# A change to a kernel

A Trainium2 kernel in raw Bass. Each change is traced through the code before it is run; then its result is given, and at the end why.

## The inputs

From the reference program:

~~~python
kernel_name = 'mk_conv_preact_d1_conv_nchw128_r4_14a504'
_drawn_inputs = setup_inputs
def setup_inputs(seed: int=0):
    np.random.seed(seed)
    _w = jnp.asarray
    def _rec_inputs():
        import jax
        import jax.numpy as jnp
        _gk = jax.random.key(seed)
        x = -0.0003957 + 1 * jax.random.normal(jax.random.fold_in(_gk, 1), (32, 32, 56, 56), jnp.float32)
        return x
    x = _rec_inputs()
    def _L0_conv_setup():
        import jax, jax.numpy as jnp
        import numpy as np
        DILATED_KS = (7, 7)
        SCALING = 1.0
        GROUPS = 1
        STRIDE = (1, 1)
        PADDING = (3, 3)
        def construct_kernel(weight, P):
            Hk, Wk = DILATED_KS
            lim_h, lim_w = (Hk // 2, Wk // 2)
            O, Cg, K = weight.shape
            ph = jnp.clip(P[0] * SCALING, -lim_h, lim_h) + lim_h
            pw = jnp.clip(P[1] * SCALING, -lim_w, lim_w) + lim_w
            ih = jnp.floor(ph).astype(jnp.int32)
            iw = jnp.floor(pw).astype(jnp.int32)
            rh = ph - ih
            rw = pw - iw
            cidx = jnp.broadcast_to(jnp.arange(Cg)[:, None], (Cg, K))
            kern = jnp.zeros((O, Cg, Hk, Wk), dtype=weight.dtype)
            corners = [(0, 0, (1 - rh) * (1 - rw)), (0, 1, (1 - rh) * rw), (1, 0, rh * (1 - rw)), (1, 1, rh * rw)]
            for di, dj, frac in corners:
                kern = kern.at[:, cidx, ih + di, iw + dj].add(weight * frac[None], mode='drop')
            return kern
        key = jax.random.key(seed)
        k1, k2, k3, k4 = jax.random.split(key, 4)
        x = jax.random.normal(k1, (32, 32, 56, 56), dtype=jnp.float32)
        weight = jax.random.normal(k2, (32, 32, 9), dtype=jnp.float32) * 0.05
        P = jax.random.normal(k3, (2, 32, 9), dtype=jnp.float32)
        bias = jax.random.normal(k4, (32,), dtype=jnp.float32) * 0.05
        return {'x': x, 'weight': weight, 'P': P, 'bias': bias}
    _L0_conv_all = _L0_conv_setup()
    _L0_conv_in = {k: v for k, v in _L0_conv_all.items() if k in ('weight', 'P', 'bias')}
    del _L0_conv_all
    return {'x': x, 'L0_conv_weight': _L0_conv_in['weight'], 'L0_conv_P': _L0_conv_in['P'], 'L0_conv_bias': _L0_conv_in['bias']}
def setup_inputs(seed=0):
    import zlib
    import numpy as np
    out = dict(_drawn_inputs(seed))
    spreads = {}
    factors = {}
    for name, (base, spread) in spreads.items():
        noise = np.random.default_rng([zlib.crc32(name.encode()), seed]).standard_normal(out[name].shape)
        drawn = base * np.exp(spread * noise) if base else spread * noise
        out[name] = jnp.asarray(drawn.astype(out[name].dtype))
    for name, factor in factors.items():
        out[name] = (out[name] * factor).astype(out[name].dtype)
    return out
~~~

## The kernel

This version passes the check below. Parts that the changes do not touch are left out, as marked.

~~~python
import concourse.bass as bass
from concourse import mybir
from contextlib import ExitStack
BATCH, CH, SIDE = 32, 32, 56
TAPS = 7
POINTS = 9
GROUPS = 4
ROWS = SIDE // GROUPS
PER = 2
UNITS = BATCH // PER
PLANE = ROWS * SIDE
PAD = TAPS // 2
WPAD = 64
QW = SIDE // 4
QS = QW + 1
N = PER * ROWS * QW
SLOTS = ROWS + 1
XLINES = PER * SLOTS
HALF = 64
X_SCALE = 256.0
W_SCALE = 2048.0
EPS = 1e-5
RING = 4
# ... lines 24 to 26 left out
BATCHES = [(0, 1), (1, 2), (3, 1), (4, 2), (6, 1), (7, 2)]
# ... lines 28 to 30 left out
OUTS = 7
NEWTON = 5
DMA = 16
LOAD = PER * GROUPS * DMA
SHIFTS = GROUPS * DMA
CHUNKS = 3
CP = CH * CHUNKS
def build(nc, x, weight, P, bias, out):
# ... lines 39 to 43 left out
    AX = mybir.AxisListType
    ctx = ExitStack()
    with ctx:
        def sb(name, shape, dt):
            return ctx.enter_context(nc.sbuf_tensor(name, shape, dt))
        def ps(name, shape):
            return ctx.enter_context(nc.psum_tensor(name, shape, fp32))
        def sem(name):
            return ctx.enter_context(nc.semaphore(name))
        xraw = sb("xraw", [128, RING * PER, PLANE], fp32)
        junk = sb("junk", [128, 2, PER, PLANE], fp16)
        moments = sb("moments", [128, 2 * PER], fp32)
        ssq = moments[:, 0:PER]
        xsum = moments[:, PER:2 * PER]
        negmean = sb("negmean", [128, PER], fp32)
        var = sb("var", [128, PER], fp32)
        rinv = sb("rinv", [128, PER], fp32)
        rtmp = sb("rtmp", [128, PER], fp32)
        scale = sb("scale", [128, PER], fp32)
        offset = sb("offset", [128, PER], fp32)
        xn = sb("xn", [128, 2, 2, XLINES, WPAD // 2], fp32)
        d = sb("d", [128, 2, XLINES, WPAD // 2], fp32)
        e = sb("e", [128, 3, 2, XLINES, QS], fp32)
        xs = sb("xs", [128, 2, NS, 2, SLOTS, QS, PER], fp16)
        xb = sb("xb", [128, 2, NS, 2, SLOTS, QS, PER], fp16)
        m11 = sb("m11", [128, N], fp32)
        eo = sb("eo", [128, N, 2], fp32)
        part = sb("part", [128, 2, N, 2], fp32)
        result = sb("result", [128, 2, PER * PLANE], fp32)
        wnat = sb("wnat", [CH, CH * POINTS], fp32)
        pts = sb("pts", [CP, 2, CHUNKS], fp32)
        offs = sb("offs", [CP, 24], fp32)
# ... lines 76 to 82 stand in the diff
        kern = sb("kern", [128, 4, 2, 2, HALF], fp32)
        sums4 = sb("sums4", [128, 5, 2, 2, HALF], fp32)
        w = sb("w", [128, 2, NS, 2, 2, HALF], fp16)
        wmax = sb("wmax", [CH, 1], fp32)
        srow = sb("srow", [1, 5], fp32)
        scales = sb("scales", [128, 3], fp32)
        biascol = sb("biascol", [128, 1], fp32)
        ones = sb("ones", [1, 128], fp32)
        unused = sb("unused", [1, 1], fp32)
        zeros = sb("zeros", [128, 512], fp16)
        ps_eo = ps("ps_eo", [128, 2, 512])
        ps_x = ps("ps_x", [128, 2, 512])
        ps_y = ps("ps_y", [128, 2, 512])
        ps_s = ps("ps_s", [128, 512])
# ... lines 97 to 102 stand in the diff
        points_loaded = sem("points_loaded")
        bias_loaded = sem("bias_loaded")
        shifted = [[sem(f"shifted_{'even' if par == 0 else 'odd'}_{b}") for b in range(THIRDS)] for par in range(2)]
        sum_ready = sem("sum_ready")
        negmean_ready = sem("negmean_ready")
        ssq_ready = sem("ssq_ready")
        folded = sem("folded")
        var_ready = sem("var_ready")
        rinv_ready = sem("rinv_ready")
        newton = sem("newton")
# ... lines 113 to 115 left out
        hi_ready = sem("hi_ready")
        lo_ready = sem("lo_ready")
        conv_done = sem("conv_done")
        m11_ready = sem("m11_ready")
        seeded = sem("seeded")
# ... lines 121 to 127 stand in the diff
        zeros_built = sem("zeros_built")
        xn_zeroed = sem("xn_zeroed")
        ends_zeroed = sem("ends_zeroed")
# ... lines 131 to 135 left out
        wmax_ready = sem("wmax_ready")
        wmax_row = sem("wmax_row")
        srow_step = sem("srow_step")
        scales_in_psum = sem("scales_in_psum")
        scales_ready = sem("scales_ready")
        kern_in_psum = sem("kern_in_psum")
        kern_ready = sem("kern_ready")
        filt_summed = sem("filt_summed")
        whi_ready = sem("whi_ready")
        wlo_ready = sem("wlo_ready")
        marked = sem("marked")
        block = ctx.enter_context(nc.Block())
        def image(r, m):
            return xraw[:, r * PER + m, :]
# ... lines 150 to 157 stand in the diff
            return 2 * u + 2
        def put(queue, u, par, m, g):
            queue.dma_start(dram_rows(out, u, m, g),
# ... lines 161 to 168 stand in the diff
            return QS - 1 if STREAMS[s] in ((1, 1), (1, 2), (2, 1), (2, 2)) else QS
        def stream(s, par, count):
            i, j = STREAMS[s]
# ... lines 172 to 179 left out
        def both(ap, step):
            return bass.AP(tensor=ap.tensor, offset=ap.offset, ap=[ap.ap[0], [step, 2], *ap.ap[1:]])
        def bank(s):
            if s in (0, 3):
                return ps_s[:, 0:N]
            if s == 6:
                return ps_eo[:, 1, 0:N]
            return {1: ps_eo, 4: ps_x, 7: ps_y}[s - (s % 3 == 2)][:, (s % 3) - 1, 0:N]
        def pair_of(t):
            return t[:, :, 0:N].rearrange("p k n -> p n k")
# ... lines 190 to 193 left out
        def filters(n):
            if n == 0:
                return sums4[:, 4:5], slice(0, 1)
# ... lines 197 to 208 stand in the diff
        def _(sp):
            def load(u, r, groups=range(GROUPS)):
                for m in range(PER):
                    for g in groups:
                        fetch(sp, u, r, m, g)
            def store(u, par):
                sp.wait_ge(combined, OUTS * u + OUTS)
                for m in range(PER):
                    for g in range(GROUPS):
# ... lines 218 to 220 left out
            sp.dma_start(biascol[:, :], bias.rearrange("(a c b) -> a c b", a=1, b=1)
                         .broadcast_to([GROUPS, CH, 1])).then_inc(bias_loaded, DMA)
            load(2, 2)
            load(3, 3)
            with sp.Fori(0, UNITS // RING - 1) as it:
                for h in range(RING):
                    u = it * RING + h
                    sp.wait_ge(seeded, 2 * u + 2)
                    sp.wait_ge(last_group_normalised, NORMS * u + NORMS)
                    load(u + RING, h)
                    store(u, h % 2)
            for u in range(UNITS - RING, UNITS - 1):
                store(u, u % 2)
            last_store(sp, 0)
            for par in range(2):
                sp.wait_ge(stored[par], LOAD * (UNITS // 2))
        @block.scalar
        def _(act):
            for m in range(PER):
                for g in (2, 3):
                    fetch(act, 0, 0, m, g)
# ... lines 242 to 251 stand in the diff
                act.wait_ge(negmean_ready, u + 1)
                if not isinstance(u, int) or u > 0:
                    act.wait_ge(folded, var_fold(u - 1))
                for m in range(PER):
                    last = act.activation(junk[:, r % 2, m, :], image(r, m), ACT.Square, bias=negmean[:, m:m + 1],
                                          accum_out=ssq[:, m:m + 1])
                last.then_inc(ssq_ready, 1)
            def root(u):
                act.wait_ge(var_ready, u + 1)
                act.activation(rinv[:, :], var[:, :], ACT.Abs_reciprocal_sqrt).then_inc(rinv_ready, 1)
            def normalise(u, r, first=False):
                act.wait_ge(newton, NEWTON * (u + 1))
                if not first:
                    act.wait_ge(differenced, DIFFS * (u - 1))
                    act.wait_ge(hi_ready, NS * (u - 1))
                    act.wait_ge(lo_ready, NS * (u - 1))
                for m in range(PER):
                    act.activation(xn[0:96, r % 2, :, SLOTS * m + 1:SLOTS * m + 1 + ROWS, 1:1 + SIDE // 2],
                                   image(r, m)[0:96, :].rearrange("p (n w k) -> p k n w", n=ROWS, k=2),
                                   ACT.Identity, bias=offset[0:96, m:m + 1],
                                   scale=scale[0:96, m:m + 1]).then_inc(normalised, 1)
            def high(u, par, s, count, first=False):
                if s == 0:
                    act.wait_ge(normalised, NORMS * (u + 1))
                    act.wait_ge(last_group_normalised, NORMS * (u + 1))
                else:
                    act.wait_ge(differenced, DIFFS * u + {1: 1, 3: 2, 4: 3, 6: 2, 7: 4}[s])
                if not first:
                    act.wait_ge(conv_done, NS * (u - 2) + s + count)
                act.activation(halves(par, 0, s, count), stream(s, par, count), ACT.Copy).then_inc(hi_ready, count)
            def middle(u, first=False):
                act.wait_ge(conv_done, NS * u + 1)
                if not first:
                    act.wait_ge(combined, OUTS * (u - 1) + 1)
                act.activation(m11[:, :], bank(0), ACT.Identity, bias=biascol[:, 0:1],
# ... lines 287 to 293 stand in the diff
                act.activation(pair_of((ps_x, ps_y)[k]).rearrange("p (n m) k -> p m n k", m=PER), photo,
                               ACT.Copy, scale=scales[:, 2:3]).then_inc(seeded, 1)
            def step(u, h, nth, nxt, stats, early, first=False, second=False):
                a = 1 - h % 2
                if nxt:
                    high(u + 1, a, *BATCHES[0], first=first)
                    high(u + 1, a, *BATCHES[1], first=first)
                middle(u, first)
                seed(u, h, 0, first)
                if stats:
                    squares(u + 2, (h + 2) % RING)
                if nxt:
                    for batch in BATCHES[2:]:
                        high(u + 1, a, *batch, first=first)
                seed(u, h, 1, first)
                if stats:
                    root(u + 2)
                if early:
                    sums(u + 3, (h + 3) % RING, nth)
                if stats:
                    normalise(u + 2, (h + 2) % RING)
            sums(0, 0, 0)
            squares(0, 0)
# ... lines 317 to 345 stand in the diff
            for h in range(RING):
                u = UNITS - RING + h
                step(u, h, (u + 3) // RING, u + 1 < UNITS, u + 2 < UNITS, u + 3 < UNITS)
            last_store(act, 1)
        @block.vector
        def _(dve):
# ... lines 352 to 362 stand in the diff
                dve.wait_ge(normalised, NORMS * (u + 1))
                dve.wait_ge(last_group_normalised, NORMS * (u + 1))
                less(e[:, 1], xn[:, par, 0, :, 0:2 * QS:2], 2, xn[:, par, 0, :, 1:2 * QS:2])
            def differences(u, par):
                half = 2 * QS + 1
                dve.wait_ge(normalised, NORMS * (u + 1))
                dve.wait_ge(last_group_normalised, NORMS * (u + 1))
                if not isinstance(u, int) or u:
                    dve.wait_ge(lo_ready, NS * u)
                even = xn[:, par, 1, :, 0:half]
                before = bass.AP(tensor=even.tensor, offset=even.offset - 1, ap=even.ap)
                less(d[:, :, :, 0:half], before, 1, xn[:, par, 0, :, 0:half])
            def second_differences(u, i):
                dve.wait_ge(differenced, DIFFS * u + 2)
                less(e[:, i], d[:, i // 2, :, 0:2 * QS:2], 2, d[:, i // 2, :, 1:2 * QS:2])
            def low(u, par, s, count):
                dve.wait_ge(hi_ready, NS * u + s + count)
                dve.tensor_tensor(halves(par, 1, s, count), stream(s, par, count), halves(par, 0, s, count),
                                  ALU.subtract).then_inc(lo_ready, count)
            def add(o, psum, x):
                dve.scalar_tensor_tensor(o, psum, scales[:, 1:2], x, ALU.mult, ALU.add).then_inc(combined, 1)
            def twice(ap):
                return ap.unsqueeze(2).broadcast_to([128, N, 2])
            def outs_0(u):
                dve.wait_ge(conv_done, NS * u + 3)
                dve.wait_ge(m11_ready, u + 1)
                add(eo[:, :, :], pair_of(ps_eo), twice(m11[:, :]))
            def outs_1(u):
                dve.wait_ge(conv_done, NS * u + 4)
                dve.wait_ge(combined, OUTS * u + 1)
                add(part[:, 0], twice(bank(3)), eo[:, :, :])
            def outs_2(u, par, nth):
                dve.wait_ge(conv_done, NS * u + 6)
                dve.wait_ge(combined, OUTS * u + 2)
                dve.wait_ge(stored[par], LOAD * nth)
                for m in range(PER):
                    add(two_phases(result[:, par, PLANE * m:PLANE * (m + 1)], 0), pair_of(ps_x)[:, m::PER],
                        part[:, 0, m::PER])
            def outs_3(u):
                dve.wait_ge(conv_done, NS * u + 7)
                dve.wait_ge(combined, OUTS * u + 1)
                add(part[:, 1], twice(bank(6)), eo[:, :, :])
            def outs_4(u, par):
                dve.wait_ge(conv_done, NS * u + 9)
                dve.wait_ge(combined, OUTS * u + 5)
# ... lines 408 to 410 left out
            def step(u, h, nth, nxt, stats):
                a = 1 - h
                if nxt:
                    odd_differences(u + 1, a)
                    differences(u + 1, a)
                if not isinstance(u, int) or u:
                    outs_4(u - 1, a)
                if stats:
                    mean(u + 2)
                if nxt:
                    low(u + 1, a, *BATCHES[0])
                    low(u + 1, a, *BATCHES[1])
                    second_differences(u + 1, 0)
                    second_differences(u + 1, 2)
                outs_0(u)
                if nxt:
                    low(u + 1, a, *BATCHES[2])
                outs_1(u)
                if stats:
                    spread(u + 2)
                if nxt:
                    low(u + 1, a, *BATCHES[3])
                if nxt:
                    low(u + 1, a, *BATCHES[4])
                outs_2(u, h, nth)
                if nxt:
                    low(u + 1, a, *BATCHES[5])
                outs_3(u)
            dve.memset(zeros[:, :], 0.0).then_inc(zeros_built, 1)
# ... lines 440 to 442 left out
            dve.memset(ones[:, :], 1.0).then_inc(ones_built, 1)
            dve.memset(xn[:, :, :, :, 0:1], 0.0).then_inc(xn_zeroed, 1)
            dve.memset(xn[:, :, :, :, 1 + SIDE // 2:WPAD // 2], 0.0).then_inc(xn_zeroed, 1)
            for par in range(2):
                dve.memset(xn[:, par, :, ::SLOTS, 1:1 + SIDE // 2], 0.0).then_inc(xn_zeroed, 1)
                dve.memset(xn[96:128, par, :, ROWS::SLOTS, 1:1 + SIDE // 2], 0.0).then_inc(xn_zeroed, 1)
            dve.wait_ge(points_loaded, 2 * DMA)
# ... lines 450 to 452 left out
            for a, b, t in ((0, 16, 0), (16, 24, 1)):
                dve.scalar_tensor_tensor(hat[:, :, a:b], pts[:, t, :].unsqueeze(2).broadcast_to([CP, CHUNKS, b - a]),
                                         float(PAD), offs[:, a:b].unsqueeze(1).broadcast_to([CP, CHUNKS, b - a]),
                                         ALU.add, ALU.add).then_inc(hats, 1)
            dve.wait_ge(hats, 3)
            dve.scalar_tensor_tensor(hat[:, :, :], hat[:, :, :], -1.0, hat[:, :, :], ALU.mult, ALU.min
                                     ).then_inc(hats, 1)
            dve.wait_ge(hats, 4)
            dve.tensor_scalar(hat[:, :, :], hat[:, :, :], 1.0, 0.0, ALU.add, ALU.max).then_inc(hats, 1)
            dve.wait_ge(weights_loaded, DMA)
            dve.tensor_reduce(wmax[:, :], wnat[:, :], AX.X, ALU.max, apply_absolute_value=True
                              ).then_inc(wmax_ready, 1)
            dve.wait_ge(hats, 5)
# ... lines 466 to 480 stand in the diff
            dve.tensor_scalar(srow[:, 0:1].bitcast(i32), srow[:, 1:2].bitcast(i32), 0x7F800000, None,
                              ALU.bitwise_and).then_inc(srow_step, 1)
            dve.wait_ge(srow_step, 3)
            dve.reciprocal(srow[:, 1:2], srow[:, 0:1]).then_inc(srow_step, 1)
            dve.wait_ge(srow_step, 4)
            dve.tensor_scalar(srow[:, 2:3], srow[:, 1:2], W_SCALE, None, ALU.mult).then_inc(srow_step, 1)
            dve.tensor_scalar(srow[:, 3:4], srow[:, 0:1], 1.0 / (W_SCALE * X_SCALE), None,
                              ALU.mult).then_inc(srow_step, 1)
            dve.tensor_scalar(srow[:, 4:5], srow[:, 1:2], W_SCALE * X_SCALE, None, ALU.mult).then_inc(srow_step, 1)
# ... lines 490 to 501 stand in the diff
                dve.wait_ge(whi_ready, n + 1)
# ... lines 503 to 531 stand in the diff
            for h in range(4):
                u = UNITS - 4 + h
                step(u, u % 2, u // 2, u + 1 < UNITS, u + 2 < UNITS)
            outs_4(UNITS - 1, 1)
        @block.gpsimd
        def _(pool):
            for t in range(2):
                pool.dma_start(pts[:, t, :], P[t:t + 1].rearrange("t c (a k) -> (t c a) k", a=CHUNKS)
                               ).then_inc(points_loaded, DMA)
            pool.dma_start(wnat[:, :], weight.rearrange("o c k -> o (c k)")).then_inc(weights_loaded, DMA)
            pool.memset(ident[:, :], 0.0).then_inc(ident_built, 1)
            pool.wait_ge(ident_built, 1)
            pool.affine_select(out=ident[:, :], in_=ident[:, :], compare_op=ALU.not_equal, fill=1.0,
                               base=0, pattern=[[-1, CH]], channel_multiplier=1).then_inc(ident_built, 1)
# ... lines 546 to 549 left out
            for n in range(CHUNKS):
                pool.wait_ge(own_built, n + 1)
                pool.affine_select(out=own[:, :], in_=own[:, :], compare_op=ALU.not_equal, fill=1.0,
# ... lines 553 to 563 stand in the diff
            for b in range(THIRDS):
                pool.memset(xb[:, :, 3 * b + 2, 1, SLOTS - 1], 0.0).then_inc(ends_zeroed, 1)
            def shift(u, par, b):
                pool.wait_ge(hi_ready, NS * u + 3 * b + 3)
                pool.wait_ge(lo_ready, NS * u + 3 * b + 3)
                line = QS * PER
                run = 3 * 2 * SLOTS * line
                src = xs[:, par, 3 * b:3 * b + 3].rearrange("p s a n q m -> p (s a n q m)")
                dst = xb[:, par, 3 * b:3 * b + 3].rearrange("p s a n q m -> p (s a n q m)")
                for g in (0, 2, 1, 3):
                    past, k = divmod(WINDOW[g] + 2, GROUPS)
                    f = WINDOW.index(k)
                    pool.dma_start(dst[32 * g:32 * g + 32, 0:run - line * past],
                                   src[32 * f:32 * f + 32, line * past:run]).then_inc(shifted[par][b], DMA)
            def newton_step(u):
                k = NEWTON * u
                pool.wait_ge(rinv_ready, u + 1)
                pool.tensor_tensor(rtmp[:, :], rinv[:, :], rinv[:, :], ALU.mult).then_inc(newton, 1)
                pool.wait_ge(newton, k + 1)
                pool.tensor_tensor(rtmp[:, :], rtmp[:, :], var[:, :], ALU.mult).then_inc(newton, 1)
                pool.wait_ge(newton, k + 2)
                pool.tensor_scalar(rtmp[:, :], rtmp[:, :], -0.5 * X_SCALE, 1.5 * X_SCALE,
                                   ALU.mult, ALU.add).then_inc(newton, 1)
# ... lines 587 to 590 left out
                pool.tensor_tensor(scale[:, :], rtmp[:, :], rinv[:, :], ALU.mult).then_inc(newton, 1)
                pool.wait_ge(newton, k + 4)
                pool.wait_ge(negmean_ready, u + 1)
                pool.tensor_tensor(offset[:, :], scale[:, :], negmean[:, :], ALU.mult).then_inc(newton, 1)
            def normalise(u):
                newton_step(u)
                pool.wait_ge(newton, NEWTON * (u + 1))
                if u > 1:
                    pool.wait_ge(differenced, DIFFS * (u - 1))
                    pool.wait_ge(hi_ready, NS * (u - 1))
                    pool.wait_ge(lo_ready, NS * (u - 1))
                for m in range(PER):
                    pool.tensor_scalar(xn[96:128, u % 2, :, SLOTS * m:SLOTS * m + ROWS, 1:1 + SIDE // 2],
                                       image(u % RING, m)[96:128, :].rearrange("p (n w k) -> p k n w", n=ROWS, k=2),
                                       scale[96:128, m:m + 1], offset[96:128, m:m + 1], ALU.mult, ALU.add
                                       ).then_inc(last_group_normalised, 1)
            pool.wait_ge(ends_zeroed, THIRDS)
            pool.wait_ge(xn_zeroed, 6)
            normalise(0)
            for u in range(UNITS):
# ... lines 611 to 627 stand in the diff
            for k in range(CHUNKS):
# ... lines 629 to 638 stand in the diff
                pe.wait_ge(sum_ready, u + 1)
                pe.wait_ge(negmean_ready, u)
                fold_columns(PER, 2 * PER)
            def variance(u):
                pe.wait_ge(ssq_ready, u + 1)
                pe.wait_ge(var_ready, u)
                fold_columns(0, PER)
            pe.wait_ge(ones_built, 1)
# ... lines 647 to 672 stand in the diff
                pe.wait_ge(lo_ready, NS * u + s + 1)
                into = bank(s).rearrange("p (n q) -> p n q", n=ROWS)
                order = [(n, q, t) for n in range(3) for q in range(2 if s < NS - 1 else 1) for t in range(2)]
                fresh = s not in (4, 5, 7, 8)
                for c, (n, q, t) in enumerate(order):
                    if n == 2 and order[c - 1][0] == 1:
                        pe.wait_ge(wlo_ready, FILTER_OF[s])
                    wide = min(QW, width(s) - q)
                    for p, xs_or_xb in ((HALF, xs), (0, xb)):
                        if c == 0 and p == 0 and s % 3 == 0:
                            pe.wait_ge(shifted[par][s // 3], SHIFTS * (nth + 1))
                        moving = xs_or_xb[:, par, s, n % 2, t:t + ROWS, q:q + wide, :]
                        last = pe.matmul(into[p:p + HALF, :, 0:PER * wide], w[:, n // 2, s, q, t, :],
                                         moving.rearrange("p n q m -> p n (q m)"),
# ... lines 687 to 693 stand in the diff
                    if s == 2 and not first:
# ... lines 695 to 704 stand in the diff
                        pe.wait_ge(combined, OUTS * u + 1)
                    if s == 7:
# ... lines 707 to 713 stand in the diff
            for h in range(4):
                u = UNITS - 4 + h
                step(u, u % 2, u // 2, u + 2 < UNITS)
def kernel(**inputs):
# ... lines 718 to 726 left out
    args.append(nc.dram_tensor("out", (BATCH, CH, SIDE, SIDE), mybir.dt.float32, kind="ExternalOutput").ap())
# ... lines 728 to 730 left out
~~~

## The check

Each version is built for the chip and then run in the instruction-level simulator with its race detector on. The run must end, and the outputs must be finite and agree with the reference within bounds. A version can fail by a data race, a semaphore race, a deadlock, NaN or inf, wrong values, a read of memory that it has not written, or a refusal by the build. The simulator fills memory that was never written with NaN and refuses most reads of bytes that still belong to an earlier tile. The race detector takes semaphore waits and drains, with what follows from them, as order. Queue order serves between TensorE's matmuls and transposes, except in the row-tile case below; on another engine it does not order a compute instruction's write after an earlier compute instruction's read, whatever the distance. It also counts as data races, when nothing orders them, two engines on one PSUM bank and 32-partition quadrant, reads included; two matmuls from different row tiles of one tiling mode into one bank and quadrant; and two Pool instructions in which different Q7 cores both read or both write the same 16 partitions, the cores being counted from each operand's start partition. A wait on an engine's compute instruction covers its earlier compute instructions. Most reads of SBUF or PSUM bytes last written under another tensor's name are refused, padding included.

## Change 1, to the kernel above

~~~diff
--- before.py
+++ after.py
@@ -76,7 +76,6 @@
         hat = sb("hat", [CP, CHUNKS, 24], fp32)
         ident = sb("ident", [CH, CH], fp32)
         eye = sb("eye", [128, 128], fp32)
-        fold = sb("fold", [128, 128], fp32)
         own = sb("own", [CP, CH], fp32)
         diag = sb("diag", [CP, CHUNKS, 16, CH], fp32)
         cols = sb("cols", [CP, CHUNKS, 8, CH], fp32)
@@ -97,6 +96,7 @@
         ps_stat = ps("ps_stat", [128, 512])
         var_ps = ps_stat[:, 0:PER]
         mean_ps = ps_stat[:, PER:2 * PER]
+        first_image = sem("first_image")
         x_loaded = [sem(f"x_loaded_{r}") for r in range(RING)]
         stored = [sem("stored_even"), sem("stored_odd")]
         weights_loaded = sem("weights_loaded")
@@ -121,7 +121,6 @@
         combined = sem("combined")
         eye_built = sem("eye_built")
         own_built = sem("own_built")
-        fold_built = sem("fold_built")
         offs_built = sem("offs_built")
         ones_built = sem("ones_built")
         ident_built = sem("ident_built")
@@ -150,8 +149,11 @@
         def dram_rows(t, u, m, g):
             return t[bass.ds(u * PER + m, 1), :, GROUPS - 1 - g::GROUPS, :].rearrange("m c n w -> (m c) n w")
         def fetch(queue, u, r, m, g):
+            early = isinstance(u, int) and u == 0 and m == 0
             queue.dma_start(image(r, m)[32 * g:32 * g + 32, :].rearrange("c (n w) -> c n w", w=SIDE),
-                            dram_rows(x, u, m, g)).then_inc(x_loaded[r], DMA)
+                            dram_rows(x, u, m, g)).then_inc(first_image if early else x_loaded[r], DMA)
+        def loaded(r, nth):
+            return LOAD * nth + (LOAD // PER if r == 0 else LOAD)
         def mean_fold(u):
             return 2 * u + 1
         def var_fold(u):
@@ -161,8 +163,8 @@
                             result[32 * g:32 * g + 32, par, PLANE * m:PLANE * (m + 1)].rearrange(
                                 "c (n w) -> c n w", w=SIDE)).then_inc(stored[par], DMA)
         def last_store(queue, first):
-            queue.wait_ge(combined, OUTS * UNITS)
             for m in range(PER):
+                queue.wait_ge(combined, OUTS * UNITS - 1 + m)
                 for g in (first, first + 2):
                     put(queue, UNITS - 1, (UNITS - 1) % 2, m, g)
         def width(s):
@@ -197,12 +199,12 @@
             if n == 1:
                 return sums4[:, 0:2], slice(1, 3)
             if n == 2:
+                return sums4[:, 2:4], slice(3, 7, 3)
+            if n == 3:
                 return kern[:, 0::2], slice(4, 6)
-            if n == 3:
-                return sums4[:, 2:4], slice(3, 7, 3)
             return kern[:, 1::2], slice(7, 9)
         FILTER_STEPS = 5
-        FILTER_OF = (1, 2, 2, 4, 3, 3, 4, 5, 5)
+        FILTER_OF = (1, 2, 2, 3, 4, 4, 3, 5, 5)
         def flat(ap):
             return ap.rearrange("p s a b c -> p s (a b c)")
         @block.sync
@@ -242,10 +244,14 @@
             act.wait_ge(ones_built, 1)
             act.activation(unused[:, :], ones[:, 0:1], ACT.Abs_reciprocal_sqrt)
             def sums(u, r, nth):
-                act.wait_ge(x_loaded[r], LOAD * (nth + 1))
-                if not isinstance(u, int) or u > 0:
+                if isinstance(u, int) and u == 0:
+                    act.wait_ge(first_image, LOAD // PER)
+                else:
+                    act.wait_ge(x_loaded[r], loaded(r, nth))
                     act.wait_ge(folded, mean_fold(u - 1))
                 for m in range(PER):
+                    if m and isinstance(u, int) and u == 0:
+                        act.wait_ge(x_loaded[r], loaded(r, nth))
                     last = act.activation(junk[:, r % 2, m, :], image(r, m), ACT.Identity, accum_out=xsum[:, m:m + 1])
                 last.then_inc(sum_ready, 1)
             def squares(u, r):
@@ -287,7 +293,7 @@
                                scale=scales[:, 1:2]).then_inc(m11_ready, 1)
             def seed(u, r, k, first=False):
                 if first:
-                    act.wait_ge(marked, k + 1)
+                    act.wait_ge(marked, 1)
                 else:
                     act.wait_ge(combined, OUTS * (u - 1) + (4, 7)[k])
                 photo = xraw[:, PER * r:PER * (r + 1), :].rearrange("p m (n k) -> p m n k", k=4)[:, :, :, k::2]
@@ -317,29 +323,50 @@
             root(0)
             act.wait_ge(xn_zeroed, 6)
             normalise(0, 0, first=True)
+            def take_filters(t):
+                act.wait_ge(kern_in_psum, 2 * t + 2)
+                act.wait_ge(scales_ready, 1)
+                act.activation(kern[:, :, :, t, :].rearrange("p j q (r o) -> p r (j q) o", r=2),
+                               (ps_eo, ps_x)[t][:, :, 0:256].rearrange("p r (v o) -> p r v o", o=CH),
+                               ACT.Copy, scale=scales[:, 0:1]).then_inc(kern_ready, 1)
             def filter_high(n):
-                act.wait_ge(filt_summed, (3, 1, 0, 2, 0)[n])
+                act.wait_ge(filt_summed, (2, 1, 3, 0, 0)[n])
                 act.wait_ge(kern_ready, 2)
                 src, dst = filters(n)
                 act.activation(flat(w[:, 0, dst]), flat(src), ACT.Copy).then_inc(whi_ready, 1)
+            take_filters(0)
+            take_filters(1)
             act.wait_ge(edges_zeroed, 2)
             high(0, 0, *BATCHES[0], first=True)
+            high(0, 0, *BATCHES[1], first=True)
             filter_high(0)
             filter_high(1)
-            high(0, 0, *BATCHES[1], first=True)
             sums(1, 1, 0)
             filter_high(2)
+            high(0, 0, *BATCHES[2], first=True)
+            high(0, 0, *BATCHES[3], first=True)
+            squares(1, 1)
+            act.wait_ge(bias_loaded, DMA)
+            middle(0, first=True)
+            high(0, 0, *BATCHES[4], first=True)
             filter_high(3)
+            high(0, 0, *BATCHES[5], first=True)
+            seed(0, 0, 0, first=True)
+            root(1)
             filter_high(4)
-            for batch in BATCHES[2:]:
-                high(0, 0, *batch, first=True)
-            squares(1, 1)
-            root(1)
+            seed(0, 0, 1, first=True)
             sums(2, 2, 0)
             normalise(1, 1, first=True)
-            act.wait_ge(bias_loaded, DMA)
-            for h in range(RING):
-                step(h, h, (h + 3) // RING, True, True, True, first=h == 0)
+            high(1, 1, *BATCHES[0], first=True)
+            high(1, 1, *BATCHES[1], first=True)
+            squares(2, 2)
+            sums(3, 3, 0)
+            for batch in BATCHES[2:]:
+                high(1, 1, *batch, first=True)
+            root(2)
+            normalise(2, 2)
+            for h in range(1, RING):
+                step(h, h, (h + 3) // RING, True, True, True)
             with act.Fori(1, UNITS // RING - 1) as it:
                 for h in range(RING):
                     step(it * RING + h, h, it + (h + 3) // RING, True, True, True)
@@ -352,11 +379,12 @@
             def mean(u):
                 dve.wait_ge(folded, mean_fold(u))
                 dve.wait_ge(newton, NEWTON * u)
-                dve.tensor_copy(negmean[:, :], mean_ps).then_inc(negmean_ready, 1)
+                dve.tensor_scalar(negmean[:, :], mean_ps, -1.0 / (SIDE * SIDE), None, ALU.mult
+                                  ).then_inc(negmean_ready, 1)
             def spread(u):
                 dve.wait_ge(folded, var_fold(u))
                 dve.wait_ge(newton, NEWTON * u)
-                dve.tensor_scalar(var[:, :], var_ps, -1.0, EPS, ALU.mult, ALU.add).then_inc(var_ready, 1)
+                dve.tensor_scalar(var[:, :], var_ps, 1.0 / (SIDE * SIDE), EPS, ALU.mult, ALU.add).then_inc(var_ready, 1)
             def less(o, x0, shift, x1):
                 dve.tensor_tensor(o, both(x0, shift), both(x1, 0), ALU.subtract).then_inc(differenced, 1)
             def odd_differences(u, par):
@@ -466,15 +494,17 @@
             dve.wait_ge(own_built, 1 + CHUNKS)
             dve.wait_ge(weights_turned, 1)
             for k in range(CHUNKS):
+                if k == 1:
+                    mean(0)
                 dve.tensor_tensor(diag[:, k], hat[:, k, 0:16].unsqueeze(2).broadcast_to([CP, 16, CH]),
                                   own[:, :].unsqueeze(1).broadcast_to([CP, 16, CH]), ALU.mult
                                   ).then_inc(diag_ready, 1)
                 dve.tensor_tensor(cols[:, k], ps_s[0:CP, CH * k:CH * k + CH].unsqueeze(1).broadcast_to([CP, 8, CH]),
                                   hat[:, k, 16:24].unsqueeze(2).broadcast_to([CP, 8, CH]), ALU.mult
                                   ).then_inc(cols_ready, 1)
-            mean(0)
+            spread(0)
             dve.wait_ge(wmax_row, 1)
-            dve.tensor_reduce(srow[:, 0:1], ps_stat[0:1, 8:8 + CH], AX.X, ALU.max).then_inc(srow_step, 1)
+            dve.tensor_reduce(srow[:, 0:1], ps_y[0:1, 0, 0:CH], AX.X, ALU.max).then_inc(srow_step, 1)
             dve.wait_ge(srow_step, 1)
             dve.tensor_scalar(srow[:, 1:2], srow[:, 0:1], 2.0 ** -60, None, ALU.max).then_inc(srow_step, 1)
             dve.wait_ge(srow_step, 2)
@@ -490,12 +520,6 @@
             dve.wait_ge(scales_in_psum, 1)
             dve.tensor_copy(scales[:, :], ps_s[:, 128:131]).then_inc(scales_ready, 1)
             dve.wait_ge(scales_ready, 1)
-            spread(0)
-            for t, pair in enumerate((ps_eo, ps_x)):
-                dve.wait_ge(kern_in_psum, 2 * t + 2)
-                dve.tensor_scalar(kern[:, :, :, t, :].rearrange("p j q (r o) -> p r (j q) o", r=2),
-                                  pair[:, :, 0:256].rearrange("p r (v o) -> p r v o", o=CH),
-                                  scales[:, 0:1], None, ALU.mult).then_inc(kern_ready, 1)
             def filter_sum(n, o, a, b):
                 dve.tensor_tensor(flat(o), flat(a), flat(b), ALU.add).then_inc(filt_summed, 1)
             def filter_low(n):
@@ -503,29 +527,45 @@
                 src, dst = filters(n)
                 dve.tensor_tensor(flat(w[:, 1, dst]), flat(src), flat(w[:, 0, dst]), ALU.subtract
                                   ).then_inc(wlo_ready, 1)
+            odd_differences(0, 0)
             dve.wait_ge(kern_ready, 2)
             filter_sum(0, sums4[:, 0:2], kern[:, 0::2], kern[:, 1::2])
-            filter_sum(1, sums4[:, 2:4], kern[:, 0:2], kern[:, 2:4])
             dve.wait_ge(filt_summed, 1)
             filter_sum(2, sums4[:, 4:5], sums4[:, 0:1], sums4[:, 1:2])
-            odd_differences(0, 0)
+            filter_sum(1, sums4[:, 2:4], kern[:, 0:2], kern[:, 2:4])
+            low(0, 0, *BATCHES[0])
+            low(0, 0, *BATCHES[1])
+            filter_low(0)
             differences(0, 0)
-            low(0, 0, *BATCHES[0])
-            filter_low(0)
-            low(0, 0, *BATCHES[1])
+            mean(1)
+            second_differences(0, 0)
+            low(0, 0, *BATCHES[2])
             filter_low(1)
-            second_differences(0, 0)
+            low(0, 0, *BATCHES[3])
+            filter_low(2)
             second_differences(0, 2)
-            mean(1)
-            for batch in BATCHES[2:4]:
-                low(0, 0, *batch)
-            for n in (2, 3, 4):
-                filter_low(n)
-            for batch in BATCHES[4:]:
-                low(0, 0, *batch)
+            low(0, 0, *BATCHES[4])
             spread(1)
-            for u in range(2):
-                step(u, u, 0, True, True)
+            low(0, 0, *BATCHES[5])
+            filter_low(3)
+            outs_0(0)
+            outs_1(0)
+            filter_low(4)
+            outs_2(0, 0, 0)
+            mean(2)
+            odd_differences(1, 1)
+            low(1, 1, *BATCHES[0])
+            low(1, 1, *BATCHES[1])
+            differences(1, 1)
+            second_differences(1, 0)
+            low(1, 1, *BATCHES[2])
+            low(1, 1, *BATCHES[3])
+            outs_3(0)
+            second_differences(1, 2)
+            spread(2)
+            low(1, 1, *BATCHES[4])
+            low(1, 1, *BATCHES[5])
+            step(1, 1, 0, True, True)
             with dve.Fori(1, UNITS // 2 - 2) as it:
                 for h in range(2):
                     step(it * 2 + h, h, it, True, True)
@@ -553,11 +593,10 @@
                                    base=-n, pattern=[[-CHUNKS, CH]], channel_multiplier=1).then_inc(own_built, 1)
             pool.memset(eye[:, :], 0.0).then_inc(eye_built, 1)
             for n, k in enumerate(range(1 - GROUPS, GROUPS)):
+                cut = eye[:, 32 * max(k, 0):128 + 32 * min(k, 0)]
                 pool.wait_ge(eye_built, n + 1)
-                pool.affine_select(out=eye[:, :], in_=eye[:, :], compare_op=ALU.not_equal, fill=1.0,
-                                   base=32 * k, pattern=[[-1, 128]], channel_multiplier=1).then_inc(eye_built, 1)
-            pool.wait_ge(eye_built, 2 * GROUPS)
-            pool.tensor_scalar(fold[:, :], eye[:, :], -1.0 / (SIDE * SIDE), None, ALU.mult).then_inc(fold_built, 1)
+                pool.affine_select(out=cut, in_=cut, compare_op=ALU.not_equal, fill=1.0, base=32 * min(k, 0),
+                                   pattern=[[-1, 128 - 32 * abs(k)]], channel_multiplier=1).then_inc(eye_built, 1)
             for par in range(2):
                 pool.memset(xs[:, par, 0::6, :, :, QS - 1, :].rearrange("p s a n m -> p s (a n) m"), 0.0
                             ).then_inc(edges_zeroed, 1)
@@ -611,17 +650,17 @@
                 shift(u, u % 2, 0)
                 if u == 0:
                     shift(u, u % 2, 1)
+                    shift(u, u % 2, 2)
                 if u + 1 < UNITS:
                     normalise(u + 1)
                 if u:
                     shift(u, u % 2, 1)
-                shift(u, u % 2, 2)
+                    shift(u, u % 2, 2)
         @block.tensor
         def _(pe):
             pe.wait_ge(zeros_built, 1)
             for n in range(8):
-                last = pe.matmul(ps_y[:, n % 2, 0:N], zeros[:, 0:128], zeros[:, 0:N], start=True, stop=True)
-            last.then_inc(marked, 1)
+                pe.matmul(ps_y[:, n % 2, 0:N], zeros[:, 0:128], zeros[:, 0:N], start=True, stop=True)
             pe.wait_ge(weights_loaded, DMA)
             pe.wait_ge(ident_built, 2)
             by_point = wnat[:, :].rearrange("o (p k) -> o k p", k=CHUNKS)
@@ -629,10 +668,10 @@
                 last = pe.matmul(ps_s[0:CP, CH * k:CH * k + CH], by_point[:, k], ident[:, :], start=True, stop=True)
             last.then_inc(weights_turned, 1)
             pe.wait_ge(wmax_ready, 1)
-            pe.matmul(ps_stat[0:1, 8:8 + CH], wmax[:, :], ident[:, :], start=True, stop=True).then_inc(wmax_row, 1)
+            pe.matmul(ps_y[0:1, 0, 0:CH], wmax[:, :], ident[:, :], start=True, stop=True).then_inc(wmax_row, 1)
             def fold_columns(a, b):
                 for p in (0, HALF):
-                    last = pe.matmul(ps_stat[p:p + HALF, a:b], fold[:, p:p + HALF], moments[:, a:b],
+                    last = pe.matmul(ps_stat[p:p + HALF, a:b], eye[:, p:p + HALF], moments[:, a:b],
                                      start=True, stop=True)
                 last.then_inc(folded, 1)
             def mean(u):
@@ -647,26 +686,33 @@
             for k in range(CHUNKS):
                 pe.wait_ge(diag_ready, k + 1)
                 pe.wait_ge(cols_ready, k + 1)
-                if k == CHUNKS - 1:
-                    pe.wait_ge(fold_built, 1)
-                    pe.wait_ge(wmax_ready, 1)
+                if k == 0:
+                    pe.wait_ge(eye_built, 2 * GROUPS)
                     mean(0)
+                if k == 1:
+                    variance(0)
+                if k == 2:
+                    pe.wait_ge(srow_step, 7)
+                    pe.matmul(ps_s[:, 128:131], ones[:, :], srow[:, 2:5], start=True, stop=True
+                              ).then_inc(scales_in_psum, 1)
                 for n in range(4):
                     last = pe.matmul((ps_eo, ps_x)[n // 2][:, n % 2, 0:256],
                                      diag[:, k, 4 * n:4 * n + 4, :].rearrange("p g c -> p (g c)"),
                                      cols[:, k].rearrange("p v o -> p (v o)"), start=k == 0, stop=k == CHUNKS - 1)
                     if k == CHUNKS - 1:
                         last.then_inc(kern_in_psum, 1)
-            pe.wait_ge(srow_step, 7)
-            pe.matmul(ps_s[:, 128:131], ones[:, :], srow[:, 2:5], start=True, stop=True).then_inc(scales_in_psum, 1)
-            variance(0)
+            def mark(n):
+                return pe.matmul((ps_x, ps_y)[n // 2 % 2][:, n % 2, 0:N], zeros[:, 0:128], zeros[:, 0:N],
+                                 start=True, stop=True)
             pe.wait_ge(kern_ready, 2)
             pe.wait_ge(scales_ready, 1)
-            for k in range(2):
-                last = pe.matmul(ps_x[:, k, 0:N], zeros[:, 0:128], zeros[:, 0:N], start=True, stop=True)
+            pe.wait_ge(hi_ready, 3)
+            for n in range(8):
+                mark(n)
+            mean(1)
+            for n in range(8):
+                last = mark(n)
             last.then_inc(marked, 1)
-            mean(1)
-            variance(1)
             def convolve(u, par, s, nth):
                 i, j = STREAMS[s]
                 pe.wait_ge(whi_ready, FILTER_OF[s])
@@ -687,7 +733,7 @@
                                          start=fresh and c == 0, stop=c == len(order) - 1,
                                          skip_group_check=not fresh)
                 last.then_inc(conv_done, 1)
-            def step(u, par, nth, stats, first=False):
+            def step(u, par, nth, stats, first=False, second=False):
                 for s in range(NS):
                     if s == 0 and not first:
                         pe.wait_ge(combined, OUTS * (u - 1) + 2)
@@ -695,10 +741,18 @@
                         pe.wait_ge(combined, OUTS * (u - 1) + 5)
                     if s == 3:
                         pe.wait_ge(m11_ready, u + 1)
-                    if s == 1 and stats:
-                        mean(u + 2)
-                    if s == 5 and stats:
-                        variance(u + 2)
+                    if first:
+                        if s == 2:
+                            variance(1)
+                        if s == 6:
+                            mean(2)
+                    elif stats:
+                        if s == 1:
+                            if second:
+                                variance(2)
+                            mean(u + 2)
+                        if s == 5:
+                            variance(u + 2)
                     if s == 4:
                         pe.wait_ge(seeded, 2 * u + 1)
                     if s == 6:
@@ -707,7 +761,7 @@
                         pe.wait_ge(seeded, 2 * u + 2)
                     convolve(u, par, s, nth)
             for u in range(2):
-                step(u, u, 0, True, first=u == 0)
+                step(u, u, 0, True, first=u == 0, second=u == 1)
             with pe.Fori(1, UNITS // 2 - 2) as it:
                 for h in range(2):
                     step(it * 2 + h, h, it, True)
~~~

### Trace

1. Hunks in order.
 - `fold` goes; `eye` replaces it.
 - `first_image` is added and `fold_built` removed.
 - `fetch` sends u=0, m=0 to `first_image`; `loaded(r, nth)` is new.
 - `last_store` waits per image.
 - `filters(2)` and `filters(3)` swap, and `FILTER_OF` changes.
 - `sums` waits per image for u=0.
 - `seed` waits `marked` 1.
 - The Act prologue is rewritten: Act evacuates `kern` from ps_eo/ps_x and unit 0's step is unrolled.
 - DVE `mean`/`spread` apply 1/3136.
 - DVE has `mean(0)` inside the k loop, `spread(0)` early, the wmax row read from ps_y, and an unrolled unit 0.
 - Pool builds `eye` by cuts and issues unit 0's third shift earlier.
 - PE moves wmax to ps_y, folds with `eye`, moves `mean(0)` to k=0 of the k loop and `variance(0)` and the scales matmul into that loop, adds marks, and gets a new statistics schedule in steps 0 and 1.

2. `eye` cuts. For k=2 the cut is columns 64:128, base 0, count 64: zero at j'=p, so column p+64. For k=-1: columns 0:96, base -32, column p-32. Both match the old `base=32*k`. `eye_built` ends at 1+7=8, which is `2 * GROUPS`. Each pass waits for the previous one (`eye_built, n + 1`). Closed.

3. Scaling. Old mean: -1/3136 inside `fold`. New: `-1.0 / (SIDE * SIDE)` on the PSUM sum. Old var: -(−S/3136)+EPS; new S/3136+EPS. Same values, and one PSUM input per VectorE instruction is legal.

4. Load counts. For u=0, m=0, four DMAs give `first_image` 64 = LOAD//PER. `x_loaded[0]` gets 64 from m=1, then 128 for u=4, so 192; `loaded(0, 1)` = 128+64 = 192. For r=1, nth=0 it is 128. In the Fori u is not an int, so `x_loaded` is used. Closed.

5. `last_store`. A unit gives 1+1+2+1 and, to reach OUTS=7, two more in `outs_4` (its adds are left out). Waiting 111 for m=0 and 112 for m=1 fits adds made in order of m.

6. Filters. DVE sums now run as 0 (`sums4[0:2]`, count 1), 2 (`sums4[4:5]`, count 2), 1 (`sums4[2:4]`, count 3). `filter_high` waits (2,1,3,0,0): n=0 reads `sums4[4:5]` at 2, n=1 reads `sums4[0:2]` at 1, n=2 reads `sums4[2:4]` at 3. Streams 3 and 6 need filter count 3, 4 and 5 need 4, 7 and 8 need 5: `FILTER_OF` agrees.

7. `take_filters`. The source is two banks of [128, 2, 8, 32]; the destination merges (j q) at step 128. Does PE share a bank with it? t=0 waits `kern_in_psum` 2, after which PE writes only ps_x in that loop; t=1 waits 4. Marks into ps_x wait `kern_ready` 2. Closed. ScalarE may read PSUM, and `seed` already uses Copy with a pointer scale.

8. wmax in ps_y bank 0. DVE reads it before `srow_step` 1; PE's marks into ps_y come after its `pe.wait_ge(srow_step, 7)`. Closed.

9. The k loop as a possible cycle.
 - PE k=0 needs diag/cols 1, then `mean(0)` gives folded 1.
 - DVE `mean(0)` before k=1 takes it, and Act `squares(0)` follows on negmean 1.
 - PE k=1 `variance(0)` gives folded 2. DVE finishes k=2, does `spread(0)`, and reaches srow 7.
 - PE k=2 then sends the scales. No cycle.
 The scales matmul into ps_s follows `cols_ready` 3, so the DVE reads of that bank are over.

10. Unit 0 and 1 progress.
 - PE `mean(1)` needs sum_ready 2, which Act gives before any wait on `marked`.
 - DVE `mean(1)` comes next, then Act `squares(1)`; PE's s=2 `variance(1)` gives folded 4 for `spread(1)`.
 - Act `sums(2)` feeds PE's s=6 `mean(2)`, folded 5, and DVE `mean(2)` follows.
 - PE step 1 s=1 does `variance(2)`, folded 6, for `spread(2)`, then Act `root(2)`.
 The fold order is m0 v0 m1 v1 m2 v2 m3 v3, matching `mean_fold`/`var_fold`. No cycle appears.

11. The ps_stat bank. `var_ps` and `mean_ps` share one bank, all quadrants. Each PE fold must follow the last DVE read.
 - `variance(0)`: ssq_ready 1 follows Act's wait on negmean_ready 1. Ordered.
 - `mean(1)`: `spread(0)` read the bank before srow_step 7, which PE waited for. Ordered.
 - `variance(1)`: ssq_ready 2 follows negmean_ready 2. Ordered.
 - `mean(2)`: sum_ready 3 comes from `sums(2, 2, 0)`, issued after `root(1)`, which waited var_ready 2. Ordered.
 - `variance(2)`: ssq_ready 3 follows negmean_ready 3. Ordered.

12. `mean(3)`. PE in step 1 at s=1 runs `variance(2)` and immediately `mean(u + 2)` with u=1. That mean waits `sum_ready` 4 and `negmean_ready` 3 only. DVE `spread(2)` waits `folded` 6, raised by that very `variance(2)`, then reads `var_ps`. Does sum_ready 4 imply var_ready 3? Act now issues `squares(2, 2)`, `sums(3, 3, 0)`, the remaining `high(1, 1, ...)`, and only then `root(2)`, whose wait is `var_ready` 3. Before this change `step` put `root(u + 2)` ahead of `sums(u + 3, ...)`, so the implication held; now it does not.

13. Could another chain order them? `sums(3)` waits `x_loaded[3]` and folded 5. The earlier Act waits for unit 1 reach DVE only at `differenced` for streams 0–2 and negmean 3, all before `spread(2)` in DVE order. From the other side, before `spread(2)` DVE waits on folded 6 (not 7), conv_done 7 and hi_ready for unit 1 up to stream 5; those Act highs have `first=True`, so no wait on PE's step 1. Neither access follows the other.

14. Consequence. PE's `mean(3)` writes ps_stat columns 2:4 while DVE may read columns 0:2 in the same bank and quadrants. Disjoint columns do not help: the Trainium skill's page on PSUM says a TensorE write and a VectorE read of one bank × quadrant collide whatever the address, and asks for a semaphore guard by bank. `pe.wait_ge(var_ready, u)` stands only in `variance`, so `variance(3)` waits for var_ready 3 too late.

15. Remaining: steady steps keep `root(u + 2)` before `sums(u + 3, ...)`, so `mean` there is covered. From `sums(4)`, issued after `root(3)`, onward the order is restored.

16. Forecast: the build and the prologue's waits go through, arithmetic is equivalent, and the first fault is the unordered pair `spread(2)` read against `mean(3)` matmuls in the ps_stat bank. It follows from the missing wait on any schedule that a happens-before detector sees, so a data race is expected.

Verdict before the run: it fails with a data race (chance of passing: 4 in 100).

### Result

The version failed with a data race.

~~~text
PsumBankConflict: PSUM bank conflict (core 0): DVE READ(ps_stat) and the earlier PE WRITE(ps_stat) both use PSUM bank 7, partitions 0-31, and nothing orders them: the earlier instruction is PE instruction #282 and engine DVE is only synchronized with PE instructions through #281.
Prior Instruction I-2812 :  PE Matmult wait:S[negmean_ready]>=3 out=[dt.float32@ps_stat_set+2:[[512, 64], [1, 2]]] in=[dt.float32@moments_set+2:[[4, 128], [1, 2]], dt.float32@eye_set:[[128, 128], [1, 64]]] start_tensor_calc=True stop_tensor_calc=True tile_size=(128, 64) tile_position=(0, 0) 
Current Instruction I-1401 : DVE TensorScalarPtr wait:S[newton]>=10 out=[dt.float32@var_set:[[2, 128], [1, 2]]] in=[dt.float32@ps_stat_set:[[512, 128], [1, 2]], 0.00031887755102040814, 0.00001] op0=AluOpType.mult reverse0=False op1=AluOpType.add reverse1=False apply_transpose=False is_tensor_scalar_addr=False is_scalar_tensor_tensor=False is_tensor_tensor_scan=False negate_second_output=False  update:S[var_ready]++1
~~~

## Trying a fix

Steps 12 to 14 found this. PE #282, with `negmean_ready`>=3, is the first matmul of `mean(3)`, into ps_stat columns 2:4. The DVE read of columns 0:2, with `newton`>=10, is `spread(2)`. The fold must wait for `var_ready` 3, and guarding `mean` covers every unit.

~~~diff
--- before.py
+++ after.py
@@ -678,4 +678,5 @@
                 pe.wait_ge(sum_ready, u + 1)
                 pe.wait_ge(negmean_ready, u)
+                pe.wait_ge(var_ready, u)
                 fold_columns(PER, 2 * PER)
             def variance(u):
~~~

`mean(3)` now follows `spread(2)`, which raises `var_ready` to 3. The new risk is a cycle, but before `spread(2)` DVE needs only `folded` 6, `conv_done` 7 and unit 1 highs that wait for no unit 1 convolution. For other units the wait was already implied, and `spread(u)` cannot raise the count early. A second fault hidden in the unrolled prologue or left-out lines is the remaining risk. Chance of passing: 87 in 100.

The patched version passed the check.

The pass confirms that the missing order was the fault the check met, and that no second fault showed behind it; the patched version was not run on a chip. The patch cures the fault and keeps the whole change. It gives up letting PE start stream 1 of unit 1 before `spread(2)`. The forecast's "DVE needs only" is false: `spread(2)` also waits for `newton` 10, which `normalise(1)` on Pool supplies. No other place needs mending.

## Why change 1 failed

The deciding rule is that two engines on one PSUM bank and quadrant need an order, whatever the columns. The check and the Trainium skill's page on PSUM both state it.

Before the change, Act's `step` ran `root(u + 2)`, which waits on `var_ready`, ahead of `sums(u + 3, ...)`, so `sum_ready` alone carried the order to PE.

On a chip an actual overlap raises `PSUM_COLLISION` and can corrupt the read, so harm is possible whenever the timings meet (not run).

The trace in hindsight. The forecast was right, and steps 12 to 14 decided it.

Step 13 is false in "reach DVE only at `differenced` for streams 0–2 and negmean 3". Stream 0 waits on `normalised` and `last_group_normalised`; `differenced` is awaited from stream 1. `root(1)` also waits for `var_ready` 2. All of these precede `spread(2)`, so the conclusion stands.

Step 5 rested on the left-out end of `outs_4`. The pass of the patched version supports steps 5, 9 and 10 for the simulator, since those lines are the same there apart from the wait added in `mean`.

To carry over. When a prologue is unrolled and one engine's calls are reordered, check each PSUM bank shared by two results: the writer's wait for one result may have covered the read of the other only through the old call order.
